# A change to a kernel

A Trainium2 kernel in raw Bass. Each change is traced through the code before it is run; then its result is given, and at the end why.

## The inputs

From the reference program:

~~~python
kernel_name = 'mk_adaln_ffn_d2_seqx_r4_64c977'
~~~

The reference program's inputs, by name, type and shape:

~~~text
x: float32 [64, 64, 256]
cond_1024: float32 [64, 256]
L0_cond_WQ_w: float32 [256, 1024]
L0_cond_WQ_b: float32 [1024]
L0_cond_WK_w: float32 [256, 1024]
L0_cond_WK_b: float32 [1024]
L0_cond_WV_w: float32 [256, 1024]
L0_cond_WV_b: float32 [1024]
L0_cond_WO_w: float32 [1024, 256]
L0_cond_WO_b: float32 [256]
L0_ffn_g_info: float32 [12, 2, 256]
L0_ffn_W_qkv: float32 [256, 768]
L0_ffn_W_proj: float32 [256, 256]
L0_ffn_b_proj: float32 [256]
L1_cond_Wx: float32 [256, 256]
L1_cond_Wh: float32 [256, 256]
L1_cond_b: float32 [256]
L1_ffn_router_w: float32 [256, 8]
L1_ffn_router_b: float32 [8]
L1_ffn_w1: float32 [8, 256, 1024]
L1_ffn_b1: float32 [8, 1024]
L1_ffn_w2: float32 [8, 1024, 256]
L1_ffn_b2: float32 [8, 256]
L1_ffn_ow1: float32 [256, 1024]
L1_ffn_ob1: float32 [1024]
L1_ffn_ow2: float32 [1024, 256]
L1_ffn_ob2: float32 [256]
~~~

## The kernel

This version passes the check below. Parts that the changes do not touch are left out, as marked.

~~~python
from contextlib import ExitStack
import numpy as np
import concourse.bass as bass
from concourse import mybir
ALU = mybir.AluOpType
ACT = mybir.ActivationFunctionType
F32 = mybir.dt.float32
F32R = mybir.dt.float32r
BF16 = mybir.dt.bfloat16
U32 = mybir.dt.uint32
X = mybir.AxisListType.X
P = 128
B, L, D = 64, 64, 256
KT = D // P
# ... lines 15 to 22 left out
E, CAP, HID = 8, 320, 1024
FT = HID // P
STEPS2 = L // 2
XROWS = E * CAP
NEG = -1.0e30
CAPT = [(0, 128), (128, 128), (256, 64)]
def shape_constants():
    p = np.arange(P)
    ident = np.eye(P, dtype=np.float32)
    band = np.full((P, 2, W0), NEG, np.float32)
# ... lines 33 to 40 left out
    band = band.reshape(P, -1)
    head8 = (p[:, None] // HD1 == np.arange(8)[None]).astype(np.float32)
    head16 = np.zeros((P, KT, H1), np.float32)
    for t in range(KT):
        head16[:, t, 8 * t:8 * t + 8] = head8
    same_head = (p[:, None] // HD1 == p[None] // HD1).astype(np.float32)
    same_seq = (p[:, None] // L == p[None] // L).astype(np.float32)
    key_diag = (p[:, None] % L == np.arange(L)[None]).astype(np.float32)
    tok_row = np.tile((np.arange(L) >= REG).astype(np.float32)[None], (P, 1))
    is_tok = ((p % L) >= REG).astype(np.float32)[:, None]
    par, b = p // B, p % B
    same_b = (b[:, None] == b[None]).astype(np.float32)
    drop = -same_b * ((par[:, None] == 1) | (par[None] == 0))
# ... lines 54 to 60 stand in the diff
    for name, a in parts.items():
        at[name] = (cols, a.shape[1])
        cols += a.shape[1]
    return np.concatenate(list(parts.values()), 1), at
def bc(ap, shape):
    return ap.unsqueeze(len(ap.shape)).broadcast_to(shape)
def build(nc, t, CONST_AT):
    with ExitStack() as outer:
        def sbuf(ctx, name, shape, dt=F32):
            return ctx.enter_context(nc.sbuf_tensor(name, shape, dt))
        def sem(ctx, name):
            return ctx.enter_context(nc.semaphore(name))
        consts = sbuf(outer, "consts", [P, sum(w for _, w in CONST_AT.values())])
        ident_h = sbuf(outer, "ident_h", [P, P], BF16)
        def const(name):
            o, w = CONST_AT[name]
            return consts[:, o:o + w]
# ... lines 78 to 86 stand in the diff
            qgblk = sbuf(outer, "qgblk", [P, KT, H1])
            sims = sbuf(outer, "sims", [P, PAIRS, 2 * H1])
            star_pass(nc, c, sbuf, sem, t, const, ident, ident_h, consts, qgblk, fq, fk, fv, sims, avw_d, xtab_d)
        x1T = sbuf(outer, "x1T", [P, KT, L, B])
        with ExitStack() as l0:
            key_bias = sbuf(l0, "key_bias", [P, PAIRS, L], BF16)
            reg_bias = sbuf(l0, "reg_bias", [P, PAIRS, 2, L], BF16)
            with ExitStack() as c:
# ... lines 95 to 101 stand in the diff
        with ExitStack() as l1:
            logits = sbuf(l1, "logits", [P, STEPS2, E])
# ... lines 104 to 113 stand in the diff
    wk = sbuf(c, "wk", [P, KT, H0 * HD0])
    wo = sbuf(c, "wo", [P, HT, D])
    wqkv = sbuf(c, "wqkv", [P, KT, 3 * D])
    bq, bk, bv = (sbuf(c, n, [P, HT]) for n in ("bq", "bk", "bv"))
    bo = sbuf(c, "bo", [P, KT])
    akT = sbuf(c, "akT", [P, HT, B])
# ... lines 120 to 128 left out
    avw_stored, rest_loaded = sem(c, "p_avw_stored"), sem(c, "p_rest_loaded")
    with ExitStack() as s:
        cond = sbuf(s, "cond", [B, D])
        condT = sbuf(s, "condT", [P, KT, B])
        avT = sbuf(s, "avT", [P, HT, B])
# ... lines 134 to 145 stand in the diff
            "p_g2_done", "p_gs_ps", "p_gs_root", "p_gs_inv", "p_gn_done", "p_pad_set"))
        block = s.enter_context(nc.Block())
        def column(name):
            return t[name].rearrange("(m p) -> p m", p=P)
        def rows(name):
            return t[name].rearrange("(k p) n -> p k n", p=P)
        loads = [
# ... lines 153 to 157 left out
            (rest_loaded, [(bq[:], column("L0_cond_WQ_b")), (bo[:], column("L0_cond_WO_b")),
                           (wq[:], rows("L0_cond_WQ_w")), (wqkv[:], rows("L0_ffn_W_qkv"))]),
        ]
        @block.sync
        def _(sp):
            for done, pieces in loads:
# ... lines 164 to 177 stand in the diff
            for k in range(KT):
                m = pe.transpose(pst[:, 0, k * B:(k + 1) * B], cond[:, k * P:(k + 1) * P], ident[0:B, 0:B])
            m.then_inc(condT_ps, 1)
            pe.wait_ge(condT_done, 1)
            for w, out, ready in ((wk, psa[:, 0], ak_ps), (wv, psa[:, 1], av_ps)):
                if w is wv:
                    pe.wait_ge(wv_loaded, 48)
                for n in range(HT):
                    for k in range(KT):
                        m = pe.matmul(out[:, n * B:(n + 1) * B], w[:, k, n * P:(n + 1) * P], condT[:, k],
                                      start=(k == 0), stop=(k == KT - 1))
                m.then_inc(ready, 1)
            pe.wait_ge(g2_done, 1)
            pe.matmul(pst[:, 1, 0:KT], const("same_head"), g2[:], start=True, stop=True).then_inc(gs_ps, 1)
            pe.wait_ge(av_done, 1)
            pe.wait_ge(wo_loaded, 16)
            for n in range(H0 // 2):
                if n >= 2:
                    pe.wait_ge(avw_done, n - 1)
                for a in range(2):
                    m = pe.matmul(psv[:, 2 * (n % 2) + a, 0:D], avT[64 * a:64 * a + 64, n],
                                  wo[64 * a:64 * a + 64, n], start=True, stop=True)
# ... lines 200 to 209 stand in the diff
            dve.wait_ge(condT_ps, 1)
            dve.tensor_copy(condT[:].rearrange("p k b -> p (k b)"), pst[:, 0, 0:KT * B]).then_inc(condT_done, 1)
            dve.wait_ge(ak_ps, 1)
            dve.tensor_tensor(akT[:], psa[:, 0].rearrange("p (m b) -> p m b", b=B), bc(bk[:], [P, HT, B]),
                              ALU.add).then_inc(ak_done, 1)
            dve.wait_ge(wv_loaded, 48)
            dve.tensor_tensor(g2[:], g[:], g[:], ALU.mult).then_inc(g2_done, 1)
            dve.wait_ge(av_ps, 1)
            dve.tensor_tensor(avT[:], psa[:, 1].rearrange("p (m b) -> p m b", b=B), bc(bv[:], [P, HT, B]),
                              ALU.add).then_inc(av_done, 1)
            dve.wait_ge(gs_root, 1)
            dve.reciprocal(g2[:], gn[:]).then_inc(gs_inv, 1)
            dve.wait_ge(gs_inv, 1)
            dve.tensor_tensor(gn[:], g2[:], g[:], ALU.mult).then_inc(gn_done, 1)
            dve.wait_ge(gn_done, 1)
            dve.tensor_tensor(qgblk[:], headones, bc(gn[:], [P, KT, H1]), ALU.mult)
            for n in range(H0 // 2):
                dve.wait_ge(avw_ps, n + 1)
                dve.tensor_copy(avw_rows[:, 2 * n:2 * n + 2], psv[:, 2 * (n % 2):2 * (n % 2) + 2, 0:D]).then_inc(avw_done, 1)
        @block.scalar
        def _(act):
            act.wait_ge(gs_ps, 1)
            act.activation(gn[:], pst[:, 1, 0:KT], ACT.Sqrt).then_inc(gs_root, 1)
    with ExitStack() as s:
# ... lines 234 to 247 left out
        S = {n: sem(s, "a_" + n) for n in names.split()}
        block = s.enter_context(nc.Block())
# ... lines 250 to 257 left out
        def _(sp):
            def load(i, first=False):
                if not first:
                    sp.wait_ge(S["xT_ps"], i)
                sp.dma_start(xrow[:], t["x"][bass.ds(i * 2, 2)].rearrange("b l d -> (b l) d")).then_inc(S["x_loaded"], 16)
                if first:
                    sp.wait_ge(avw_stored, 16)
                else:
                    sp.wait_ge(S["y_ps"], i)
                sp.dma_start(avw[:], avw_d[bass.ds(i * 2 * H0, 2 * H0)]).then_inc(S["avw_loaded"], 16)
            load(0, True)
            with sp.Fori(1, PAIRS) as i:
                load(i)
# ... lines 271 to 274 left out
        def _(pe):
            def turn_x(i):
                pe.wait_ge(S["x_loaded"], i * 16 + 16)
                for k in range(KT):
                    m = pe.transpose(bank[X_BANK][:, k * P:(k + 1) * P], xrow[:, k * P:(k + 1) * P], ident)
                m.then_inc(S["xT_ps"], 1)
# ... lines 281 to 300 left out
            def weights(i, last=False):
# ... lines 302 to 317 left out
                pe.transpose(bank[A_BANK][0:2 * H0, 0:P], acond[:], ident).then_inc(S["aT_ps"], 1)
# ... lines 319 to 347 left out
            def through_wo(i):
# ... lines 349 to 357 left out
                m.then_inc(S["y_ps"], 1)
# ... lines 359 to 366 left out
            def masked_qkv(i, last=False):
                pe.wait_ge(S["y_done"], i + 1)
# ... lines 369 to 388 left out
            pe.wait_ge(rest_loaded, 64)
# ... lines 390 to 421 left out
        def _(dve):
            def bias_out(i):
                for half in range(2):
                    dve.wait_ge(S["q_ps"], i * 2 + half + 1)
                    dve.tensor_tensor(qT[:, 4 * half:4 * half + 4], bank[Q_BANK[half]][:].rearrange("p (m n) -> p m n", n=P),
                                      bc(bq[:, 4 * half:4 * half + 4], [P, 4, P]), ALU.add).then_inc(S["q_done"], 1)
# ... lines 428 to 435 left out
            def softmax(i):
                for half in range(2):
# ... lines 438 to 442 left out
                    dve.tensor_tensor(prob4(half), slots(half),
                                      bc(half_of(mx, half).rearrange("p (n s) -> p n s", s=SPB), [P, 2, SPB, W0]),
                                      ALU.subtract).then_inc(S["sub_done"], 1)
# ... lines 446 to 462 left out
        def _(act):
# ... lines 464 to 522 left out
        def _(pool):
# ... lines 524 to 556 left out
def classes(nc, c, sbuf, sem, const, ident, sims, key_bias, reg_bias):
# ... lines 558 to 574 left out
    block = c.enter_context(nc.Block())
    @block.scalar
    def _(act):
        act.activation(root[:], sims[:, :, H1:2 * H1], ACT.Sqrt).then_inc(rooted, 1)
    @block.tensor
    def _(pe):
        pe.wait_ge(ext_done, 1)
        pe.transpose(ps_s[0:2, 0:P], ext[:], ident).then_inc(extT_ps, 1)
        pe.wait_ge(end_set, 1)
        pe.matmul(ps_s[:, P:P + 2], ones2[:], endrow[:], start=True, stop=True).then_inc(end_ps, 1)
        pe.wait_ge(diag_done, 1)
        for n in range(4):
            m = pe.matmul(ps[:, n], seq_h[:], diag[:, 8 * n:8 * n + 8].rearrange("p a b -> p (a b)"), start=True, stop=True)
        m.then_inc(key_ps, 1)
        for n in range(8):
            if n >= 1:
                pe.wait_ge(reg_done, n)
            for q in range(2):
                m = pe.matmul(ps_reg[:, q, 0:4 * L], first_h[:, q],
                              diag[:, 4 * n:4 * n + 4].rearrange("p a b -> p (a b)"), start=True, stop=True)
            m.then_inc(reg_ps, 1)
    @block.vector
    def _(dve):
# ... lines 598 to 644 left out
def masked_pass(nc, c, sbuf, sem, t, const, ident, ident_h, fq, fk, fv, key_bias, reg_bias, x1T, x1_d):
# ... lines 646 to 665 left out
    pr = c.enter_context(nc.psum_tensor("mpr", [P, 512], F32))
# ... lines 667 to 671 left out
    S = {n: sem(c, "m_" + n) for n in names.split()}
    block = c.enter_context(nc.Block())
    head8 = const("head8")
    sflat = score[:].rearrange("p n c -> p (n c)")[:, 0:NSLOT * L].rearrange("p (s k) -> p s k", k=L)
    @block.sync
    def _(sp):
        sp.dma_start(wp[:], t["L0_ffn_W_proj"].rearrange("(k p) n -> p k n", p=P)).then_inc(S["w_loaded"], 16)
        sp.dma_start(bp[:], t["L0_ffn_b_proj"].partition_broadcast(P)).then_inc(S["w_loaded"], 16)
        def step(i):
            sp.wait_ge(S["xb_done"], i)
            sp.dma_start(xrow[:], t["x"][bass.ds(i * 2, 2)].rearrange("b l d -> (b l) d")).then_inc(S["x_loaded"], 16)
            sp.wait_ge(S["x1_done"], i + 1)
            sp.dma_start(x1_d[bass.ds(i * 2, 2)].rearrange("b l d -> (b l) d"), x1[:]).then_inc(S["stored"], 16)
        step(0)
        with sp.Fori(1, PAIRS) as i:
            step(i)
        sp.wait_ge(S["stored"], 16 * PAIRS)
# ... lines 689 to 694 left out
    def _(pool):
# ... lines 696 to 707 left out
        def residual(i):
            pool.wait_ge(S["x_loaded"], i * 16 + 16)
            pool.wait_ge(S["x1_done"], i)
            pool.tensor_tensor(xb[:], xrow[:], bp[:], ALU.add).then_inc(S["xb_done"], 1)
# ... lines 712 to 730 left out
    def _(pe):
# ... lines 732 to 804 left out
    def _(dve):
# ... lines 806 to 811 left out
        def softmax_sub(i):
            dve.wait_ge(S["max_done"], i + 1)
            dve.wait_ge(S["prob_done"], i)
            dve.tensor_tensor(prob[:], sflat, bc(mx[:], [P, NSLOT, L]), ALU.subtract).then_inc(S["sub_done"], 1)
        def softmax_sum(i):
            dve.wait_ge(S["exp_done"], i + 1)
            dve.tensor_reduce(sm[:], prob[:], X, ALU.add).then_inc(S["sum_done"], 1)
            dve.wait_ge(S["sum_done"], i + 1)
            dve.reciprocal(sm[:], sm[:]).then_inc(S["inv_done"], 1)
        def registers(i):
# ... lines 822 to 828 left out
            dve.tensor_reduce(reg[:].rearrange("p k s r -> p (k s) r"), regh[:].rearrange("p n h r -> p n r h"), X,
                              ALU.add).then_inc(S["rsum_done"], 1)
# ... lines 831 to 833 left out
            dve.tensor_tensor(reg[:], reg[:], o, ALU.add).then_inc(S["radd_done"], 1)
            dve.wait_ge(S["radd_done"], i + 1)
            dve.tensor_scalar(o, reg[:], 0.5, None, ALU.mult).then_inc(S["reg_done"], 1)
        def residual(i):
            dve.wait_ge(S["x_ps"], i + 1)
            dve.wait_ge(S["xb_done"], i + 1)
            dve.wait_ge(S["x1T_ps"], i)
            dve.wait_ge(S["stored"], i * 16)
            dve.tensor_tensor(x1[:], px[:, 0:D], xb[:], ALU.add).then_inc(S["x1_done"], 1)
# ... lines 843 to 865 left out
    def _(act):
# ... lines 867 to 869 left out
        def queries(i):
            act.wait_ge(S["s_ps"], i)
            act.copy(kp[:], fk[:, :, bass.ds(i * P, P)]).then_inc(S["k_set"], 1)
            act.copy(q[:], fq[:, :, bass.ds(i * P, P)]).then_inc(S["q_set"], 1)
        def stage_v(i):
            act.wait_ge(S["r_ps"], i)
            act.copy(v[:], fv[:, bass.ds(i, 1)].rearrange("p a b -> p (a b)")).then_inc(S["v_set"], 1)
# ... lines 877 to 883 left out
        def weights(i):
            for n in range(3):
                act.wait_ge(S["pT_ps"], i * 3 + n + 1)
                w = 4 if n < 2 else 1
                act.copy(probT[:, 4 * n:4 * n + w].rearrange("p m n -> p (m n)"),
                         (pt[0], pt[1], pr)[n][:, 0:w * P]).then_inc(S["pT_done"], 1)
# ... lines 890 to 917 left out
        with act.Fori(2, PAIRS - 2) as i:
            step(i)
        step(PAIRS - 2, last=True)
        weights(PAIRS - 1)
# ... lines 922 to 928 stand in the diff
    rw = sbuf(c, "rw", [P, KT, E])
    rbias, ob2 = sbuf(c, "rbias", [P, E]), sbuf(c, "ob2", [P, D])
    cond = sbuf(c, "rcond", [B, D])
    h = [sbuf(c, f"h{u}", [P, KT, 2 * B]) for u in range(2)]
    hid = sbuf(c, "ohid", [P, FT, P])
    hid_hi, hid_lo = sbuf(c, "ohid_hi", [P, FT, P], F32R), sbuf(c, "ohid_lo", [P, FT, P], F32R)
    ow2_hi, ow2_lo = sbuf(c, "ow2_hi", [P, FT, D], F32R), sbuf(c, "ow2_lo", [P, FT, D], F32R)
    y = sbuf(c, "oy", [P, D])
    ph = [[c.enter_context(nc.psum_tensor(f"ph{u}{m}", [P, 512], F32)) for m in range(KT)] for u in range(2)]
# ... lines 938 to 947 stand in the diff
            (cond[:], t["cond_1024"]), (wx[:], t["L1_cond_Wx"].rearrange("(k p) n -> p k n", p=P)),
            (wh[:], t["L1_cond_Wh"].rearrange("(k p) n -> p k n", p=P)),
            (b[:], t["L1_cond_b"].rearrange("(m p) -> p m", p=P)),
        ]
        rest = [
            (ob1[:], t["L1_ffn_ob1"].rearrange("(m p) -> p m", p=P)),
            (rw[:], t["L1_ffn_router_w"].rearrange("(k p) n -> p k n", p=P)),
            (rbias[:], t["L1_ffn_router_b"].partition_broadcast(P)), (ob2[:], t["L1_ffn_ob2"].partition_broadcast(P)),
            (ow1[:], t["L1_ffn_ow1"].rearrange("(k p) n -> p k n", p=P)),
            (ow2[:], t["L1_ffn_ow2"].rearrange("(k p) n -> p k n", p=P)),
        ]
        for what, done in ((loads, "loaded"), (rest, "rest_loaded")):
# ... lines 960 to 971 stand in the diff
            for m in range(KT):
                for k in range(KT):
                    pe.matmul(ph[u][m][:, 0:P], wx[:, k, m * P:(m + 1) * P],
                              x1T[:, k, bass.ds(j * 2, 2)].rearrange("p t b -> p (t b)"),
                              start=(k == 0), stop=(k == KT - 1), skip_group_check=True)
        def step(j, u, par, first=False):
            src, o = (h[1 - u], B) if par == 0 else (h[u], 0)
            if first:
                pe.wait_ge(S["h0_done"], 1)
            else:
                pe.wait_ge(S["h_done"], j * 4 + 2 * par)
            for k in range(KT):
                for m in range(KT):
                    ins = pe.matmul(ph[u][m][:, par * B:(par + 1) * B], wh[:, k, m * P:(m + 1) * P], src[:, k, o:o + B],
                                    start=False, stop=True, skip_group_check=True)
                    if k == KT - 1:
                        ins.then_inc(S["h_ps"], 1)
        def mlp_up(j, u):
            pe.wait_ge(S["h_done"], j * 4 + 4)
            pe.wait_ge(S["hid_done"], j * 8)
            for half in range(2):
# ... lines 993 to 997 left out
                m.then_inc(S["hid_ps"], 1)
        def rows_and_logits(j, u):
            pe.wait_ge(S["row_done"], j)
            pe.wait_ge(S["logit_done"], j)
# ... lines 1002 to 1005 left out
            m.then_inc(S["row_ps"], 1)
        def mlp_down(j):
            pe.wait_ge(S["y_done"], j)
            pe.wait_ge(S["hi_done"], j + 1)
            pe.wait_ge(S["lo_done"], j + 1)
# ... lines 1011 to 1014 left out
            m.then_inc(S["y_ps"], 1)
        pe.wait_ge(S["loaded"], 64)
        for k in range(KT):
            m = pe.transpose(py[:, k * B:(k + 1) * B], cond[:, k * P:(k + 1) * P], ident[0:B, 0:B])
        m.then_inc(S["condT_ps"], 1)
# ... lines 1020 to 1030 left out
        pe.wait_ge(S["rest_loaded"], 96)
        pair(1, 1, True)
        pe.wait_ge(S["ow2_lo_done"], 1)
# ... lines 1034 to 1041 left out
    def _(act):
        act.wait_ge(S["loaded"], 64)
        act.wait_ge(S["condT_ps"], 1)
        act.copy(h[1][:, :, B:], py[:, 0:KT * B].rearrange("p (k b) -> p k b", b=B)).then_inc(S["h0_done"], 1)
        def split(j):
            act.wait_ge(S["hid_done"], j * 8 + 8)
            act.wait_ge(S["y_ps"], j)
            act.copy(hid_hi[:], hid[:]).then_inc(S["hi_done"], 1)
        def tanh(n, u):
            for par in range(2):
                for m in range(KT):
                    act.wait_ge(S["h_ps"], n * 8 + (4 * u + 2 * par + m + 1))
                    act.activation(h[u][:, m, par * B:(par + 1) * B], ph[u][m][:, par * B:(par + 1) * B], ACT.Tanh,
                                   bias=b[:, m:m + 1]).then_inc(S["h_done"], 1)
        tanh(0, 0)
        tanh(0, 1)
        act.wait_ge(S["rest_loaded"], 96)
        act.copy(ow2_hi[:], ow2[:]).then_inc(S["ow2_hi_done"], 1)
        split(0)
        with act.Fori(1, STEPS2 // 2) as n:
            for u in range(2):
                tanh(n, u)
                split(n * 2 + u - 1)
        split(STEPS2 - 1)
    @block.vector
    def _(dve):
        def two_steps(j):
            dve.wait_ge(S["lo_done"], j)
            for half in range(2):
                dve.wait_ge(S["hid_ps"], j * 2 + half + 1)
                for n in range(4):
                    f = 4 * half + n
# ... lines 1074 to 1080 stand in the diff
            dve.wait_ge(S["y_ps"], j)
            dve.wait_ge(S["hi_done"], j + 1)
# ... lines 1083 to 1090 stand in the diff
        dve.tensor_tensor(ow2_lo[:], ow2[:], ow2_hi[:].bitcast(F32), ALU.subtract).then_inc(S["ow2_lo_done"], 1)
        low(0)
        with dve.Fori(1, STEPS2) as j:
            two_steps(j)
            out(j - 1)
            low(j)
        out(STEPS2 - 1)
def load_expert(nc, eng, t, e, w1, w2, b1, loaded):
    eng.dma_start(w1, t["L1_ffn_w1"][bass.ds(e, 1)].rearrange("a (k p) n -> p (a k) n", p=P)).then_inc(loaded, 16)
# ... lines 1100 to 1140 stand in the diff
                     t["L1_ffn_b2"].rearrange("e d -> (e d)").partition_broadcast(P)).then_inc(S["b2_loaded"], 16)
        sp.wait_ge(S["scattered"], 16 * STEPS2)
# ... lines 1143 to 1157 stand in the diff
                sp.wait_ge(S["w1_lo"], e + 1)
                sp.wait_ge(S["w2_lo"], e + 1)
# ... lines 1160 to 1207 stand in the diff
        flat = "p j e -> p (j e)"
        pe.matmul(pxT[:, 0, 0:STEPS2 * E], const("same_b"), count[:].rearrange(flat), start=True, stop=False)
        pe.matmul(pxT[:, 0, 0:STEPS2 * E], const("drop"), hot[:].rearrange(flat), start=False, stop=False)
        pe.matmul(pxT[:, 0, 0:STEPS2 * E], const("before"),
                  count[:, STEPS2 - 1].unsqueeze(1).broadcast_to(big), start=False, stop=True).then_inc(S["rank_ps"], 1)
        pe.wait_ge(S["idx_done"], 1)
        def turn(e, n, u):
            pe.wait_ge(x_loaded[u], n * 32 + 32)
            pe.wait_ge(S["xT_lo"], e)
# ... lines 1217 to 1219 left out
            m.then_inc(S["xT_ps"], 1)
        def up(e, n, u):
            for part in ("xT_hi", "xT_lo", "w1_hi", "w1_lo"):
                pe.wait_ge(S[part], e + 1)
            for f in range(FT):
                pe.wait_ge(S["hid_act"] if f % 2 == 0 else S["hid_dve"], e * 4 + max(f // 2 - 1, 0))
                for k in range(KT):
                    hi, lo = w1_hi[:, k, f * P:(f + 1) * P], w1_lo[:, k, f * P:(f + 1) * P]
                    pe.matmul(phid[f % 4][:, 0:CAP], lo, xT_hi[:, k], start=(k == 0), stop=False)
                    pe.matmul(phid[f % 4][:, 0:CAP], hi, xT_lo[:, k], start=False, stop=False)
                    m = pe.matmul(phid[f % 4][:, 0:CAP], hi, xT_hi[:, k], start=False, stop=(k == KT - 1))
                m.then_inc(S["hid_ps"], 1)
        def down(e, u):
# ... lines 1233 to 1239 stand in the diff
                        pe.wait_ge(S["hid_hi"], e * FT + f + 1)
                        pe.wait_ge(S["hid_lo"], e * FT + f + 1)
                    hi, lo = hT_hi[:, f, o:o + w], hT_lo[:, f, o:o + w]
                    pe.matmul(out, lo, w2_hi[:, f], start=(f == 0), stop=False)
                    pe.matmul(out, hi, w2_lo[:, f], start=False, stop=False)
                    m = pe.matmul(out, hi, w2_hi[:, f], start=False, stop=(f == FT - 1))
                m.then_inc(S["y_ps"], 1)
# ... lines 1247 to 1261 left out
    def _(act):
        def high_first(e, u, n):
            act.wait_ge(e_loaded[u], n * 48 + 48)
            act.wait_ge(S["hid_ps"], e * FT)
            act.copy(w1_hi[:], ew1[u]).then_inc(S["w1_hi"], 1)
        def high_rows(e):
            act.wait_ge(S["xT_ps"], e + 1)
            act.copy(xT_hi[:], pxT[:, :, 0:CAP]).then_inc(S["xT_hi"], 1)
        def high_second(e, u):
            act.wait_ge(S["y_ps"], e * 3)
            act.copy(w2_hi[:], ew2[u]).then_inc(S["w2_hi"], 1)
        def hidden(e, u):
            for f in range(FT):
                if f % 2 == 0:
                    act.wait_ge(S["hid_ps"], e * FT + (f + 1))
                    act.activation(hT[:, f], phid[f % 4][:, 0:CAP], ACT.Relu, bias=eb1[u][:, f:f + 1]).then_inc(S["hid_act"], 1)
                    act.wait_ge(S["hid_act"], e * 4 + (f // 2 + 1))
                else:
                    act.wait_ge(S["hid_dve"], e * 4 + (f // 2 + 1))
                act.copy(hT_hi[:, f], hT[:, f]).then_inc(S["hid_hi"], 1)
# ... lines 1282 to 1297 left out
    def _(dve):
# ... lines 1299 to 1313 left out
        m.then_inc(S["hot_done"], 1)
        dve.wait_ge(S["rank_ps"], 1)
# ... lines 1316 to 1322 left out
        dve.tensor_tensor(idx[:], gap[:], const("own"), ALU.add).then_inc(S["idx_done"], 1)
        dve.wait_ge(S["b2_loaded"], 16)
        def low_rows(e):
            dve.wait_ge(S["xT_hi"], e + 1)
            dve.tensor_tensor(xT_lo[:], pxT[:, :, 0:CAP], xT_hi[:].bitcast(F32), ALU.subtract).then_inc(S["xT_lo"], 1)
        def one(n, u, last=False):
            e = n * 2 + u
            for f in range(FT):
                if f % 2 == 1:
                    dve.wait_ge(S["hid_ps"], e * FT + (f + 1))
                    dve.tensor_scalar(hT[:, f], phid[f % 4][:, 0:CAP], eb1[u][:, f:f + 1], 0.0, ALU.add, ALU.max).then_inc(S["hid_dve"], 1)
                if f > 0:
# ... lines 1335 to 1349 stand in the diff
        with dve.Fori(1, E // 2 - 1) as n:
            one(n, 0)
# ... lines 1352 to 1362 stand in the diff
          "L1_ffn_b1", "L1_ffn_w2", "L1_ffn_b2", "L1_ffn_ow1", "L1_ffn_ob1", "L1_ffn_ow2", "L1_ffn_ob2"]
def kernel(**inputs):
    import concourse.bacc as bacc
    from concourse.bass_utils import run_bass_kernel_spmd as run
# ... lines 1367 to 1377 left out
~~~

## The check

Each version is built for the chip and then run in the instruction-level simulator with its race detector on. The run must end, and the outputs must be finite and agree with the reference within bounds. A version can fail by a data race, a semaphore race, a deadlock, NaN or inf, wrong values, a read of memory that it has not written, or a refusal by the build. The simulator fills memory that was never written with NaN and refuses most reads of bytes that still belong to an earlier tile.

## Change 1, to the kernel above

~~~diff
--- before.py
+++ after.py
@@ -54,7 +54,9 @@
     before = (b[:, None] < b[None]).astype(np.float32)
     e_minus = np.tile(np.arange(E, dtype=np.float32)[None] - E, (P, 1))
     own = (XROWS + np.arange(STEPS2)[None] * P + p[:, None]).astype(np.float32)
-    parts = dict(ident=ident, band=band, head8=head8, head16=head16.reshape(P, -1), same_head=same_head,
+    tok = (b[:, None] * L + par[:, None] + 2 * np.arange(STEPS2)[None]).astype(np.float32)
+    free_id = (B * L + 4 * p[:, None] + np.arange(4)[None]).astype(np.float32)
+    parts = dict(tok=tok, free_id=free_id, ident=ident, band=band, head8=head8, head16=head16.reshape(P, -1), same_head=same_head,
                  same_seq=same_seq, key_diag=key_diag, tok_row=tok_row, is_tok=is_tok, same_b=same_b,
                  drop=drop.astype(np.float32), before=before, e_minus=e_minus, own=own)
     at, cols = {}, 0
@@ -78,9 +80,9 @@
         ident = const("ident")
         avw_d = nc.dram_tensor("avw_d", [B * H0, D], F32).ap()
         x1_d = nc.dram_tensor("x1_d", [B, L, D], F32).ap()
-        xtab_d = nc.dram_tensor("xtab_d", [XROWS + B * L, D], F32).ap()
-        ytab_d = nc.dram_tensor("ytab_d", [XROWS + B * L, D], F32).ap()
-        fq = sbuf(outer, "fq", [P, KT, B * L])
+        xtab_d = nc.dram_tensor("xtab_d", [XROWS + B * L, D + 1], F32).ap()
+        fq_room = sbuf(outer, "fq", [P, STEPS2 * (D + 1)])
+        fq = fq_room[:, 0:KT * B * L].rearrange("p (k n) -> p k n", k=KT)
         fk = sbuf(outer, "fk", [P, KT, B * L])
         fv = sbuf(outer, "fv", [P, PAIRS, D])
         with ExitStack() as c:
@@ -95,7 +97,7 @@
                 classes(nc, c, sbuf, sem, const, ident, sims, key_bias, reg_bias)
             with ExitStack() as c:
                 masked_pass(nc, c, sbuf, sem, t, const, ident, ident_h, fq, fk, fv, key_bias, reg_bias, x1T, x1_d)
-        h_rows = fv
+        h_rows = fq_room[:].rearrange("p (j d) -> p j d", d=D + 1)
         room = fk[:].rearrange("p k n -> p (k n)")
         ew1 = [room[:, u * 4096:u * 4096 + 2048].rearrange("p (k n) -> p k n", k=KT) for u in range(2)]
         ew2 = [room[:, u * 4096 + 2048:u * 4096 + 4096].rearrange("p (k n) -> p k n", k=FT) for u in range(2)]
@@ -104,10 +106,10 @@
             eb1 = [sbuf(l1, f"eb1_{u}", [P, FT]) for u in range(2)]
             e_loaded = [sem(l1, f"e_loaded{u}") for u in range(2)]
             with ExitStack() as c:
-                recurrence(nc, c, sbuf, sem, t, const, ident, x1T, h_rows, logits, ytab_d,
+                recurrence(nc, c, sbuf, sem, t, const, ident, x1T, h_rows, logits, x1_d, fv,
                            ew1, ew2, eb1, e_loaded)
             with ExitStack() as c:
-                experts(nc, c, sbuf, sem, t, const, ident, h_rows, logits, x1_d, xtab_d, ytab_d, fq, x1T,
+                experts(nc, c, sbuf, sem, t, const, ident, h_rows, logits, x1_d, xtab_d, fv, x1T,
                         ew1, ew2, eb1, e_loaded)
 def star_pass(nc, c, sbuf, sem, t, const, ident, ident_h, consts, qgblk, fq, fk, fv, sims, avw_d, xtab_d):
     wq = sbuf(c, "wq", [P, KT, H0 * HD0])
@@ -134,12 +136,13 @@
         wv = fk[:, :, 0:H0 * HD0]
         avw_rows = fv[0:B, 0:H0]
         g, g2, gn = (sbuf(s, n, [P, KT]) for n in ("g", "g2", "gn"))
-        zero = sbuf(s, "zero", [P, 4 * D])
+        unused = sbuf(s, "unused", [P, 4, D + 1])
         pst = s.enter_context(nc.psum_tensor("pst", [P, 2, 512], F32))
         psa = s.enter_context(nc.psum_tensor("psa", [P, 2, 512], F32))
         psv = s.enter_context(nc.psum_tensor("psv", [B, 4, 512], F32))
-        key_loaded, wv_loaded, wo_loaded, zero_set, zeroed = (sem(s, n) for n in (
-            "p_key_loaded", "p_wv_loaded", "p_wo_loaded", "p_zero_set", "p_zeroed"))
+        key_loaded, wv_loaded, wo_loaded, unused_zero, unused_set, filled = (sem(s, n) for n in (
+            "p_key_loaded", "p_wv_loaded", "p_wo_loaded", "p_unused_zero", "p_unused_set",
+            "p_filled"))
         condT_ps, condT_done, ak_ps, ak_done, av_ps, av_done, avw_ps, avw_done = (sem(s, n) for n in (
             "p_condT_ps", "p_condT_done", "p_ak_ps", "p_ak_done", "p_av_ps", "p_av_done", "p_avw_ps", "p_avw_done"))
         g2_done, gs_ps, gs_root, gs_inv, gn_done, pad_set = (sem(s, n) for n in (
@@ -164,14 +167,14 @@
                 for dst, src in pieces:
                     with nc.allow_non_contiguous_dma(reason="bias columns"):
                         sp.dma_start(dst, src).then_inc(done, 16)
-            sp.wait_ge(zero_set, 1)
+            sp.wait_ge(unused_set, 1)
             parts = XROWS // P // 4
             for n in range(parts):
                 sp.dma_start(xtab_d[n * 4 * P:(n + 1) * 4 * P].rearrange("(p r) d -> p (r d)", p=P),
-                             zero[:]).then_inc(zeroed, 16)
+                             unused[:].rearrange("p r d -> p (r d)")).then_inc(filled, 16)
             sp.wait_ge(avw_done, H0 // 2)
             sp.dma_start(avw_d.rearrange("(b h) d -> b h d", h=H0), avw_rows).then_inc(avw_stored, 16)
-            sp.wait_ge(zeroed, 16 * parts)
+            sp.wait_ge(filled, 16 * parts)
         @block.tensor
         def _(pe):
             pe.wait_ge(key_loaded, 64)
@@ -200,10 +203,12 @@
                 m.then_inc(avw_ps, 1)
         @block.vector
         def _(dve):
-            dve.memset(zero[:], 0.0).then_inc(zero_set, 1)
+            dve.memset(unused[:], 0.0).then_inc(unused_zero, 1)
             dve.memset(kblk[:], 0.0)
             dve.memset(acond[:], 0.0).then_inc(pad_set, 1)
             dve.wait_ge(key_loaded, 64)
+            dve.wait_ge(unused_zero, 1)
+            dve.tensor_copy(unused[:, :, D].bitcast(U32), const("free_id")).then_inc(unused_set, 1)
             dve.tensor_copy(ident_h[:], ident)
             for n in range(SPB // 2):
                 dve.tensor_copy(band_h[:, n], const("band"))
@@ -922,7 +927,7 @@
         turned(PAIRS - 2)
         out(PAIRS - 1)
         turned(PAIRS - 1)
-def recurrence(nc, c, sbuf, sem, t, const, ident, x1T, h_rows, logits, ytab_d, ew1, ew2, eb1, e_loaded):
+def recurrence(nc, c, sbuf, sem, t, const, ident, x1T, h_rows, logits, x1_d, x1_rows, ew1, ew2, eb1, e_loaded):
     wx, wh = sbuf(c, "wx", [P, KT, D]), sbuf(c, "wh", [P, KT, D])
     b, ob1 = sbuf(c, "rb", [P, KT]), sbuf(c, "ob1", [P, FT])
     ow1, ow2 = sbuf(c, "ow1", [P, KT, HID]), sbuf(c, "ow2", [P, FT, D])
@@ -938,10 +943,12 @@
     pm = [c.enter_context(nc.psum_tensor(f"pm{n}", [P, 512], F32)) for n in range(2)]
     py = c.enter_context(nc.psum_tensor("py", [P, 512], F32))
     pr = c.enter_context(nc.psum_tensor("prow", [P, 512], F32))
-    names = ("loaded rest_loaded condT_ps h0_done h_ps h_done hid_ps hid_done hi_done lo_done ow2_hi_done ow2_lo_done y_ps y_done stored row_ps row_done logit_done")
+    names = ("loaded rest_loaded x1_loaded base_done condT_ps h0_done h_ps h_done hid_ps hid_done hi_done lo_done ow2_hi_done ow2_lo_done y_ps y_done stored row_ps row_done logit_done")
     S = {n: sem(c, "r_" + n) for n in names.split()}
     block = c.enter_context(nc.Block())
-    ytok = ytab_d[XROWS:].rearrange("(j p) d -> j p d", p=P)
+    def by_parity(ap, par, j, n):
+        return ap.rearrange("b (j r) d -> b j r d", r=2)[:, bass.ds(j, n), par]
+    CHUNK = STEPS2 // 4
     @block.sync
     def _(sp):
         loads = [
@@ -960,12 +967,26 @@
             for dst, src in what:
                 with nc.allow_non_contiguous_dma(reason="bias columns"):
                     sp.dma_start(dst, src).then_inc(S[done], 16)
+        for n in range(4):
+            for par in range(2):
+                sp.dma_start(x1_rows[64 * par:64 * par + 64, n * CHUNK:(n + 1) * CHUNK],
+                             by_parity(x1_d, par, n * CHUNK, CHUNK)).then_inc(S["x1_loaded"], 16)
         for e in range(2):
             load_expert(nc, sp, t, e, ew1[e], ew2[e], eb1[e], e_loaded[e])
         with sp.Fori(0, STEPS2) as j:
             sp.wait_ge(S["y_done"], j + 1)
-            sp.dma_start(ytok[bass.ds(j, 1)].rearrange("a p d -> p (a d)"), y[:]).then_inc(S["stored"], 16)
-        sp.wait_ge(S["stored"], 16 * STEPS2)
+            for par in range(2):
+                sp.dma_start(by_parity(t["out"], par, j, 1).rearrange("b j d -> b (j d)"),
+                             y[64 * par:64 * par + 64]).then_inc(S["stored"], 16)
+        sp.wait_ge(S["stored"], 32 * STEPS2)
+    @block.gpsimd
+    def _(pool):
+        pool.wait_ge(S["rest_loaded"], 96)
+        for n in range(4):
+            pool.wait_ge(S["x1_loaded"], 32 * (n + 1))
+            with pool.Fori(n * CHUNK, (n + 1) * CHUNK) as j:
+                row = x1_rows[:, bass.ds(j, 1)].rearrange("p a d -> p (a d)")
+                pool.tensor_tensor(row, row, ob2[:], ALU.add).then_inc(S["base_done"], 1)
     @block.tensor
     def _(pe):
         def inputs(j, u):
@@ -1074,7 +1095,7 @@
                     dve.tensor_scalar(hid[:, f], pm[half][:, n * P:(n + 1) * P], ob1[:, f:f + 1], 0.0,
                                       ALU.add, ALU.max).then_inc(S["hid_done"], 1)
             dve.wait_ge(S["row_ps"], j + 1)
-            dve.tensor_copy(h_rows[:, bass.ds(j, 1)].rearrange("p a d -> p (a d)"), pr[:, 0:D]).then_inc(S["row_done"], 1)
+            dve.tensor_copy(h_rows[:, bass.ds(j, 1), 0:D].rearrange("p a d -> p (a d)"), pr[:, 0:D]).then_inc(S["row_done"], 1)
             dve.tensor_tensor(logits[:, bass.ds(j, 1)].rearrange("p a e -> p (a e)"), pr[:, D:D + E], rbias[:],
                               ALU.add).then_inc(S["logit_done"], 1)
         def low(j):
@@ -1083,8 +1104,11 @@
             dve.tensor_tensor(hid_lo[:], hid[:], hid_hi[:].bitcast(F32), ALU.subtract).then_inc(S["lo_done"], 1)
         def out(j):
             dve.wait_ge(S["y_ps"], j + 1)
-            dve.wait_ge(S["stored"], j * 16)
-            dve.tensor_tensor(y[:], py[:, 0:D], ob2[:], ALU.add).then_inc(S["y_done"], 1)
+            dve.wait_ge(S["stored"], j * 32)
+            dve.wait_ge(S["base_done"], j + 1)
+            dve.tensor_tensor(y[:], py[:, 0:D], x1_rows[:, bass.ds(j, 1)].rearrange("p a d -> p (a d)"),
+                              ALU.add).then_inc(S["y_done"], 1)
+        dve.tensor_copy(h_rows[:, :, D].bitcast(U32), const("tok"))
         dve.wait_ge(S["rest_loaded"], 96)
         two_steps(0)
         dve.wait_ge(S["ow2_hi_done"], 1)
@@ -1100,41 +1124,39 @@
     eng.dma_start(w2, t["L1_ffn_w2"][bass.ds(e, 1)].rearrange("a (k p) n -> p (a k) n", p=P)).then_inc(loaded, 16)
     with nc.allow_non_contiguous_dma(reason="bias columns"):
         eng.dma_start(b1[:], t["L1_ffn_b1"][bass.ds(e, 1)].rearrange("a (m p) -> p (a m)", p=P)).then_inc(loaded, 16)
-def experts(nc, c, sbuf, sem, t, const, ident, h_rows, logits, x1_d, xtab_d, ytab_d, fq, x1T, ew1, ew2, eb1,
+def experts(nc, c, sbuf, sem, t, const, ident, h_rows, logits, x1_d, xtab_d, fv, x1T, ew1, ew2, eb1,
             e_loaded):
     big = [P, STEPS2, E]
     eq, cand, hot, count, rank = (sbuf(c, n, big) for n in ("eq", "cand", "hot", "count", "rank"))
     top, eid, pos, ok, slot, gap = (sbuf(c, n, [P, STEPS2]) for n in ("top", "eid", "pos", "ok", "slot", "gap"))
     ones = sbuf(c, "ones", [P, STEPS2])
     idx = sbuf(c, "idx", [P, STEPS2], U32)
-    spare = fq[:].rearrange("p k n -> p (k n)")
-    b2 = spare[:, 0:E * D].rearrange("p (e d) -> p e d", d=D)
-    spare = spare[:, E * D:]
-    xe, ye = ([spare[:, (n + u) * 3 * D:(n + u + 1) * 3 * D].rearrange("p (i d) -> p i d", d=D) for u in range(2)] for n in (0, 2))
-    hT = spare[:, 12 * D:12 * D + FT * CAP].rearrange("p (f n) -> p f n", n=CAP)
+    def cut(room, at, shape):
+        n = int(np.prod(shape))
+        names = " ".join("abcd"[:len(shape)])
+        return room[:, at:at + n].rearrange(f"p ({names}) -> p {names}", **dict(zip("abcd", shape)))
+    v_room, x_room = fv[:].rearrange("p j d -> p (j d)"), x1T[:].rearrange("p k t b -> p (k t b)")
+    b2 = cut(v_room, 0, (E, D))
+    ye = [cut(v_room, (E + 3 * u) * D, (3, D)) for u in range(2)]
+    hT = cut(v_room, (E + 6) * D, (FT, CAP))
+    xe = [cut(x_room, 3 * u * (D + 1), (3, D + 1)) for u in range(2)]
+    base = [cut(x_room, 6 * (D + 1) + 3 * u * D, (3, D)) for u in range(2)]
     w1_hi, w1_lo = (sbuf(c, n, [P, KT, HID], F32R) for n in ("ew1_hi", "ew1_lo"))
     w2_hi, w2_lo = (sbuf(c, n, [P, FT, D], F32R) for n in ("ew2_hi", "ew2_lo"))
     xT_hi, xT_lo = sbuf(c, "xeT_hi", [P, KT, CAP], F32R), sbuf(c, "xeT_lo", [P, KT, CAP], F32R)
     hT_hi, hT_lo = sbuf(c, "ehT_hi", [P, FT, CAP], F32R), sbuf(c, "ehT_lo", [P, FT, CAP], F32R)
-    room = x1T[:].rearrange("p k t b -> p (k t b)")[:, 0:4 * 4 * D].rearrange("p (n j d) -> p n j d", n=4, d=D)
-    got, res = [room[:, u] for u in range(2)], [room[:, 2 + u] for u in range(2)]
     pxT = c.enter_context(nc.psum_tensor("pxT", [P, KT, 512], F32))
     phid = [c.enter_context(nc.psum_tensor(f"phid{n}", [P, 512], F32)) for n in range(4)]
     pyo = [c.enter_context(nc.psum_tensor(f"pyo{n}", [P, 512], F32)) for n in range(2)]
-    names = ("b2_loaded hot_done rank_ps idx_done scattered xT_ps xT_hi xT_lo hid_ps hid_act hid_dve "
-             "hid_hi hid_lo w1_hi w1_lo w2_hi w2_lo y_ps y_done")
+    names = ("b2_loaded hot_done rank_ps idx_done base_zero scattered xT_ps xT_hi xT_lo hid_ps hid_act hid_dve "
+             "hid_hi hid_lo w1_hi w1_lo w2_hi w2_lo y_ps b2_done y_done")
     S = {n: sem(c, "e_" + n) for n in names.split()}
     step = sem(c, "e_step")
     x_loaded = [sem(c, f"e_x_loaded{u}") for u in range(2)]
+    base_loaded = [sem(c, f"e_base_loaded{u}") for u in range(2)]
     y_stored = [sem(c, f"e_y_stored{u}") for u in range(2)]
-    res_loaded = [sem(c, f"e_res_loaded{u}") for u in range(2)]
-    gathered = [sem(c, f"e_gathered{u}") for u in range(2)]
-    out_stored = [sem(c, f"e_out_stored{u}") for u in range(2)]
-    summed = sem(c, "e_summed")
     block = c.enter_context(nc.Block())
-    GROUPS = STEPS2 // 4
-    def by_parity(ap, g, par):
-        return ap.rearrange("b (j r) d -> b j r d", r=2)[:, bass.ds(g * 4, 4), par]
+    x1_table, out_table = (a.rearrange("b l d -> (b l) d") for a in (x1_d, t["out"]))
     @block.sync
     def _(sp):
         sp.dma_start(b2.rearrange("p e d -> p (e d)"),
@@ -1143,15 +1165,8 @@
         def load_rows(e, u):
             sp.dma_start(xe[u][:, 0:2], xtab_d[bass.ds(e * CAP, 2 * P)].rearrange("(n p) d -> p n d", p=P)).then_inc(x_loaded[u], 16)
             sp.dma_start(xe[u][0:64, 2], xtab_d[bass.ds(e * CAP + 2 * P, 64)]).then_inc(x_loaded[u], 16)
-        def store(e, u):
-            sp.wait_ge(S["y_done"], e * 3 + 3)
-            sp.dma_start(ytab_d[bass.ds(e * CAP, 2 * P)].rearrange("(n p) d -> p n d", p=P), ye[u][:, 0:2]).then_inc(y_stored[u], 16)
-            sp.dma_start(ytab_d[bass.ds(e * CAP + 2 * P, 64)], ye[u][0:64, 2]).then_inc(y_stored[u], 16)
         for u in range(2):
             load_rows(u, u)
-        for u in range(2):
-            for par in range(2):
-                sp.dma_start(res[u][64 * par:64 * par + 64], by_parity(x1_d, u, par)).then_inc(res_loaded[u], 16)
         with sp.Fori(0, E // 2 - 1) as n:
             for u in range(2):
                 e = n * 2 + u
@@ -1160,48 +1175,42 @@
                 sp.wait_ge(S["hid_act"], e * 4 + 4)
                 sp.wait_ge(S["hid_dve"], e * 4 + 4)
                 load_expert(nc, sp, t, e + 2, ew1[u], ew2[u], eb1[u], e_loaded[u])
-                store(e, u)
+                sp.wait_ge(y_stored[u], n * 48 + 48)
                 load_rows(e + 2, u)
-        for u in range(2):
-            store(E - 2 + u, u)
-        with sp.Fori(0, GROUPS // 2 - 1) as n:
-            for u in range(2):
-                g = n * 2 + u
-                sp.wait_ge(summed, g + 1)
-                for par in range(2):
-                    sp.dma_start(by_parity(t["out"], g, par), got[u][64 * par:64 * par + 64]).then_inc(out_stored[u], 16)
-                for par in range(2):
-                    sp.dma_start(res[u][64 * par:64 * par + 64], by_parity(x1_d, g + 2, par)).then_inc(res_loaded[u], 16)
-        for u in range(2):
-            g = GROUPS - 2 + u
-            sp.wait_ge(summed, g + 1)
-            for par in range(2):
-                sp.dma_start(by_parity(t["out"], g, par), got[u][64 * par:64 * par + 64]).then_inc(out_stored[u], 16)
-        for u in range(2):
-            sp.wait_ge(out_stored[u], 32 * (GROUPS // 2))
     @block.gpsimd
     def _(pool):
-        def low_weights(e, u, n):
-            pool.wait_ge(S["w1_hi"], e + 1)
-            pool.tensor_tensor(w1_lo[:], ew1[u], w1_hi[:].bitcast(F32), ALU.subtract).then_inc(S["w1_lo"], 1)
+        last_token = pool.to_reg(B * L - 1)
+        def low_second(e, u):
             pool.wait_ge(S["w2_hi"], e + 1)
             pool.tensor_tensor(w2_lo[:], ew2[u], w2_hi[:].bitcast(F32), ALU.subtract).then_inc(S["w2_lo"], 1)
-        low_weights(0, 0, 0)
+        def token(u, i, w):
+            return bass.IndirectOffsetOnAxis(xe[u][0:w, i, D:D + 1].bitcast(U32), 0)
+        def residual(u, n):
+            pool.wait_ge(x_loaded[u], n * 32 + 32)
+            pool.wait_ge(S["y_done"], n * 6 + 3 * u)
+            for i, (o, w) in enumerate(CAPT):
+                pool.indirect_dma_start(base[u][0:w, i], None, x1_table, token(u, i, w), bounds_check=last_token,
+                                        oob_is_err=False).then_inc(base_loaded[u], 16)
+        def rows_out(u, n):
+            for i, (o, w) in enumerate(CAPT):
+                pool.wait_ge(S["y_done"], n * 6 + (3 * u + i + 1))
+                pool.indirect_dma_start(out_table, token(u, i, w), ye[u][0:w, i], None, bounds_check=last_token,
+                                        oob_is_err=False).then_inc(y_stored[u], 16)
+        for u in range(2):
+            pool.memset(base[u], 0.0).then_inc(S["base_zero"], 1)
+        low_second(0, 0)
         pool.wait_ge(S["idx_done"], 1)
         for j in range(STEPS2):
             pool.indirect_dma_start(xtab_d, bass.IndirectOffsetOnAxis(idx[:, j:j + 1], 0), h_rows[:, j], None).then_inc(S["scattered"], 16)
-        low_weights(1, 1, 0)
-        with pool.Fori(1, E // 2) as n:
-            for u in range(2):
-                low_weights(n * 2 + u, u, n)
+        pool.wait_ge(S["base_zero"], 2)
+        residual(0, 0)
+        for e in range(1, E):
+            low_second(e, e % 2)
+            residual(e % 2, e // 2)
+            rows_out((e - 1) % 2, (e - 1) // 2)
+        rows_out(1, E // 2 - 1)
         for u in range(2):
-            pool.wait_ge(y_stored[u], 32 * E // 2)
-        for g in range(GROUPS):
-            u = g % 2
-            pool.wait_ge(out_stored[u], g // 2 * 32)
-            for i in range(4):
-                pool.indirect_dma_start(got[u][:, i], None, ytab_d,
-                                        bass.IndirectOffsetOnAxis(idx[:, g * 4 + i:g * 4 + i + 1], 0)).then_inc(gathered[u], 16)
+            pool.wait_ge(y_stored[u], 48 * (E // 2))
     @block.tensor
     def _(pe):
         pe.wait_ge(S["hot_done"], 1)
@@ -1233,7 +1242,7 @@
             pe.wait_ge(S["w2_hi"], e + 1)
             pe.wait_ge(S["w2_lo"], e + 1)
             for i, (o, w) in enumerate(CAPT):
-                pe.wait_ge(S["y_done"], e * 3 + max(i - 1, 0))
+                pe.wait_ge(S["b2_done"], e * 3 + max(i - 1, 0))
                 out = pyo[0 if i != 1 else 1][0:w, 0:D]
                 for f in range(FT):
                     if i == 0:
@@ -1335,15 +1344,23 @@
                     low(e, f - 1)
             low(e, FT - 1)
             if not last:
+                low_first(e + 1, 1 - u)
                 low_rows(e + 1)
             for i, (o, w) in enumerate(CAPT):
                 dve.wait_ge(S["y_ps"], e * 3 + (i + 1))
-                dve.wait_ge(y_stored[u], n * 32)
+                dve.wait_ge(y_stored[u], n * 48)
+                dve.wait_ge(base_loaded[u], n * 48 + 48)
                 dve.tensor_tensor(ye[u][0:w, i], pyo[0 if i != 1 else 1][0:w, 0:D],
-                                  b2[0:w, bass.ds(e, 1)].rearrange("p a d -> p (a d)"), ALU.add).then_inc(S["y_done"], 1)
+                                  b2[0:w, bass.ds(e, 1)].rearrange("p a d -> p (a d)"), ALU.add).then_inc(S["b2_done"], 1)
+                dve.wait_ge(S["b2_done"], e * 3 + (i + 1))
+                dve.tensor_tensor(ye[u][0:w, i], ye[u][0:w, i], base[u][0:w, i], ALU.add).then_inc(S["y_done"], 1)
         def low(e, f):
             dve.wait_ge(S["hid_hi"], e * FT + (f + 1))
             dve.tensor_tensor(hT_lo[:, f], hT[:, f], hT_hi[:, f].bitcast(F32), ALU.subtract).then_inc(S["hid_lo"], 1)
+        def low_first(e, u):
+            dve.wait_ge(S["w1_hi"], e + 1)
+            dve.tensor_tensor(w1_lo[:], ew1[u], w1_hi[:].bitcast(F32), ALU.subtract).then_inc(S["w1_lo"], 1)
+        low_first(0, 0)
         low_rows(0)
         one(0, 0)
         one(0, 1)
@@ -1352,11 +1369,6 @@
             one(n, 1)
         one(E // 2 - 1, 0)
         one(E // 2 - 1, 1, True)
-        with dve.Fori(0, GROUPS // 2) as n:
-            for u in range(2):
-                dve.wait_ge(gathered[u], n * 64 + 64)
-                dve.wait_ge(res_loaded[u], n * 32 + 32)
-                dve.tensor_tensor(got[u][:], got[u][:], res[u][:], ALU.add).then_inc(summed, 1)
 _NAMES = ["x", "cond_1024", "L0_cond_WQ_w", "L0_cond_WQ_b", "L0_cond_WK_w", "L0_cond_WK_b", "L0_cond_WV_w",
           "L0_cond_WV_b", "L0_cond_WO_w", "L0_cond_WO_b", "L0_ffn_g_info", "L0_ffn_W_qkv", "L0_ffn_W_proj",
           "L0_ffn_b_proj", "L1_cond_Wx", "L1_cond_Wh", "L1_cond_b", "L1_ffn_router_w", "L1_ffn_router_b", "L1_ffn_w1",
~~~

### Trace

**Step 1. Hunks in order.**
- Constants: `tok` and `free_id` are added.
- `build`: `xtab_d` rows become 257 wide, `ytab_d` goes, `fq` becomes a view of `fq_room` [128, 8224], and `h_rows` moves onto that room. `fv` goes to `recurrence` as `x1_rows` and to `experts`.
- `star_pass`: `zero` becomes `unused` [128,4,257], with an id in column 256. Semaphores are `unused_zero`, `unused_set` and `filled`.
- `recurrence`: new `x1_loaded` and `base_done`, eight loads of `x1_d`, a Pool block adding `ob2`, and stores straight to `out` with `stored` by 32.
- `experts`: `cut` views over `fv` and `x1T`, gathers into `base`, scatters to `out`, `b2_done` split from `y_done`. `w1_lo` moves to Vector, and the final gather loop goes.

**Step 2. Sizes.** `STEPS2*(D+1)` = 32·257 = 8224, and `fq` needs 2·4096 = 8192, so the view fits. In `v_room` (8192): `b2` 0–2047, `ye` 2048–3583, `hT` 3584–6143. In `x_room` (8192): `xe` 0–1541, `base` 1542–3077. No views overlap. Growth of the constants is 36 columns, 144 bytes, which is small.

**Step 3. Filling the table.** Do the ids arrive before the DMA? `memset(unused[:])` raises `unused_zero`, and the copy into column D follows `wait_ge(unused_zero, 1)` and raises `unused_set`, on which SP waits. `free_id` runs from 4096 to 4607, above the bound 4095. Shapes [128,4] agree. `parts` = 2560/128/4 = 5, so all 2560 slot rows are written, and `wait_ge(filled, 16 * parts)` takes the total count, 80.

**Step 4. Token ids.** Partition p = 64·par + b holds step 2j + par of sequence b, as in `x1T[:, k, ds(j*2,2)]` flattened `(t b)`. `tok` = b·64 + par + 2j is the matching row of `(b l) d`. Column D is disjoint from the `0:D` that `row_done` covers, and the scatter reads it in the next block.

**Step 5. The residual loads in the recurrence.** SP issues, without a wait in between:

`sp.dma_start(x1_rows[64 * par:64 * par + 64, ...], ...).then_inc(S["x1_loaded"], 16)`

for n = 0..3 and par = 0, 1: eight DMAs, all adding to one semaphore, final value 128. Pool waits `pool.wait_ge(S["x1_loaded"], 32 * (n + 1))`, hence 32, 64, 96, 128.

Is 32 proof that the two chunk-0 DMAs landed? Each DMA has 64 partitions on its slowest dimension on both sides, so it spreads over 16 engines, each posting its own +1. With eight in flight, 32 may be composed, for instance, of 15 from DMA 0, 15 from DMA 1 and 2 from DMA 2. The Trainium skill, in "DMA: Bandwidth & Descriptors", says exactly this of two DMAs in flight that share one semaphore: the wait for a multiple of 16 can pass before the earlier DMA has fully landed. It adds that completion is not FIFO per issuing engine. Sitting on the one SP queue therefore does not close the question.

After the first wait Pool runs `tensor_tensor(row, row, ob2[:], ALU.add)` on j = 0..7, in place. Nothing else orders those reads and writes after DMAs 0 and 1: `rest_loaded` covers only earlier loads. At n = 1 and n = 2 (64 and 96) the same holds. Only n = 3, at 128, takes the complete count. Three waits can therefore be met by different sets of increments.

**Step 6. Do other shared semaphores do this?** `loaded` takes 4 pieces and is waited on at 64; `rest` takes 6 pieces and is waited on at 96: both totals. `e_loaded[u]` and `x_loaded[u]` are per slot, and the next group is issued only after the previous one is consumed. `stored` at `j * 32` is waited on before the next `y`, so only one pair is in flight. `y_stored[u]` and `base_loaded[u]` are waited on at multiples of 48, the whole of three DMAs. The partial waits on `x1_loaded` stand alone.

**Step 7. `out` in the recurrence.** `out(j)` waits `base_done` ≥ j+1 and reads row j after Pool's add of that row. At j = 0 `stored` ≥ 0; at j = 16, 512; at j = 31, 992. SP ends on 1024 before the block closes, so the scatters of `experts` come after these stores.

**Step 8. Expert order on Pool.** Pool runs `low_second(0)`, scatters, `residual(0, 0)`, then for e = 1..7 `low_second(e)`, `residual`, `rows_out(e-1)`. Can it lock?
- e = 1: `residual(1, 0)` needs `y_done` ≥ 3. Expert 0's y needs `base_loaded[0]` ≥ 48, already issued.
- e = 2: `xe[0]` is reloaded after `y_stored[0]` ≥ 48, from `rows_out(0, 0)`, issued in trip 1. `residual(0, 1)` needs `y_done` ≥ 6; Vector for expert 1 needs `y_stored[1]` ≥ 0 and `base_loaded[1]` ≥ 48, issued in trip 1. Vector runs `low_rows(2)` before those y's, and its rows depend on trip 1, which needs only expert 0's.
- e = 7: `residual(1, 3)` needs `y_done` ≥ 21, experts 0 to 6. `rows_out(1, 3)` then waits up to 24.

The printed waits form no cycle. The ScalarE call order and PE's order of `turn` and `down` are left out, so nothing further is claimed.

**Step 9. Reuse in the experts.** `xe[u]` is reloaded after `y_stored[u]`; its scatters waited on `y_done`, which follows the turn and the gathers. `base[u]` is refilled after `y_done` ≥ 3e. `memset(base)` precedes the gathers through `wait_ge(S["base_zero"], 2)`, so skipped rows hold zero. `w1_lo` is rewritten after `w1_hi`, which ScalarE raises only after `hid_ps` reaches e·8. For `pyo`, i = 2 waits `b2_done` ≥ 3e+1, when bank 0 has been read. The `ye` add waits on `b2_done` 3e+i+1 before reading its own output.

**Step 10. Meaning.** A routed token gets x1 + expert + b2 over the earlier out-of-expert value, a dropped one keeps the recurrence's value; this is what the removed gather chose by `idx`. Sources stay finite.

**Step 11. Weighing.** The first fault met is `x1_loaded`: waits at 32, 64 and 96 with eight unordered DMAs incrementing it. Values may well come out right if the DMAs finish in order, but a detector of ambiguous semaphore waits should object. The same looseness also leaves the Pool adds unordered with the loads, as a data race; the ambiguous wait is its cause and the more direct label. The forecast is a semaphore race, with some chance of the finding being reported as a data race or not at all.

Verdict before the run: it fails with a semaphore race (chance of passing: 23 in 100).

### Result

The version failed with a semaphore race.

~~~text
SemaphoreRace: Pool (I-2322) waits for semaphore $204 r_x1_loaded >= 32, which can be met by SP (I-2282) (incremented it to 16), SP (I-2283) (incremented it to 32) and also by SP (I-2288) (incremented it to 112), SP (I-2289) (incremented it to 128): on hardware the wait may pass after either.
~~~

## Trying a fix

Step 5 already found it: Pool's `r_x1_loaded >= 32` is met by I-2282 and I-2283 (16, 32) or by the later I-2288 and I-2289 (112, 128). Each chunk needs its own semaphore, so that 32 is its total. One wait at 128 would also be sound, but would discard the chunking.

~~~diff
--- before.py
+++ after.py
@@ -944,5 +944,6 @@
     py = c.enter_context(nc.psum_tensor("py", [P, 512], F32))
     pr = c.enter_context(nc.psum_tensor("prow", [P, 512], F32))
-    names = ("loaded rest_loaded x1_loaded base_done condT_ps h0_done h_ps h_done hid_ps hid_done hi_done lo_done ow2_hi_done ow2_lo_done y_ps y_done stored row_ps row_done logit_done")
+    names = ("loaded rest_loaded base_done condT_ps h0_done h_ps h_done hid_ps hid_done hi_done lo_done ow2_hi_done ow2_lo_done y_ps y_done stored row_ps row_done logit_done")
+    x1_loaded = [sem(c, f"r_x1_loaded{n}") for n in range(4)]
     S = {n: sem(c, "r_" + n) for n in names.split()}
     block = c.enter_context(nc.Block())
@@ -971,5 +972,5 @@
             for par in range(2):
                 sp.dma_start(x1_rows[64 * par:64 * par + 64, n * CHUNK:(n + 1) * CHUNK],
-                             by_parity(x1_d, par, n * CHUNK, CHUNK)).then_inc(S["x1_loaded"], 16)
+                             by_parity(x1_d, par, n * CHUNK, CHUNK)).then_inc(x1_loaded[n], 16)
         for e in range(2):
             load_expert(nc, sp, t, e, ew1[e], ew2[e], eb1[e], e_loaded[e])
@@ -984,5 +985,5 @@
         pool.wait_ge(S["rest_loaded"], 96)
         for n in range(4):
-            pool.wait_ge(S["x1_loaded"], 32 * (n + 1))
+            pool.wait_ge(x1_loaded[n], 32)
             with pool.Fori(n * CHUNK, (n + 1) * CHUNK) as j:
                 row = x1_rows[:, bass.ds(j, 1)].rearrange("p a d -> p (a d)")
~~~

Each of the four semaphores receives two increments of 16 and is waited on at 32, its full total, so no later chunk can satisfy an earlier wait and Pool's in-place adds follow their loads. The patch adds three semaphores to `recurrence`, 23 in all against 27 created in `experts`, so room is likely. The remaining risk is a fault in the experts that the first one hid, such as the indirect gathers and scatters or an unprinted ScalarE order. Passing is more likely than not. Chance of passing: 77 in 100.

The patched version passed the check.

The pass confirms that the three edits cure the race, with the chunked overlap kept and nothing given up; the patched version was not run on a chip. The printed code shows no second place to mend. The forecast's "27 created in `experts`" is wrong: 21 names, `step` and three pairs make 28. The 23 for `recurrence` is right. The forecast left the ScalarE order, which is not printed, as a risk.

## Why change 1 failed

The deciding rule is in the Trainium skill, "DMA: Bandwidth & Descriptors": when DMAs in flight share one semaphore, a wait for a multiple of 16 can pass before the earlier DMA has landed, and completion is not FIFO per issuing engine. Before the change, the `x1_d` loads in `experts` had `res_loaded[u]`, one semaphore per slot, refilled only after `summed`.

A chip could be harmed: Pool's in-place add on row j may read bytes not yet landed, or have its sum overwritten by the late load, and `out` then receives that row. That corruption was not run.

The trace in hindsight. Step 5 decided it: it set the waits 32, 64 and 96 against eight unordered DMAs of 16. One clause of step 9 is false: it says that skipped rows hold zero, but `pool.memset(base[u], 0.0)` runs only once for each slot, so from a slot's second expert on a skipped row of `base[u]` may keep what an earlier gather left there. That does not reach `out`, because `rows_out` skips the same row by the same id. Step 6's claim that the other waits take whole groups fits the runs: the patched version changes only `x1_loaded` and passes. That run also found no fault in the Pool order of step 8 or the reuse of step 9 in the simulator. Step 8 left open what rested on left-out lines. Step 11's second label, a data race on the Pool adds, has the same cause and goes with the repair.

To carry over. When a change streams several DMAs onto one semaphore and a consumer waits for partial counts, check whether an increment that the wait did not count can arrive in place of a counted one. It cannot if it is ordered after the wait, or after the increments that the wait counted. If it can, give each group its own semaphore, issue the next group only after the wait, or wait once for the total of everything issued.
